# A change to a kernel

A Trainium2 kernel in raw Bass. Each change is traced through the code before it is run; then its result is given, and at the end why.

## The inputs

From the reference program:

~~~python
kernel_name = 'mk_flamingo_gated_d2_seqx_r8_3cb2fe'
~~~

The reference program's inputs, by name, type and shape:

~~~text
x: float32 [4, 256, 256]
ctx_2048: float32 [4, 256, 256]
mask_BxS2_if1: int32 [4, 256]
g_xattn: float32 [2]
g_ffn: float32 [2]
L0_xattn_Wh: float32 [2, 128, 128]
L0_xattn_wg_w: float32 [256, 256]
L0_xattn_wo_w: float32 [256, 256]
L0_xattn_gn_gamma: float32 [256]
L0_xattn_gn_beta: float32 [256]
L0_ffn_router_w: float32 [8, 256]
L0_ffn_gate_w: float32 [8, 176, 256]
L0_ffn_up_w: float32 [8, 176, 256]
L0_ffn_down_w: float32 [8, 256, 176]
L1_xattn_w_q: float32 [256, 256]
L1_xattn_w_k: float32 [64, 256]
L1_xattn_w_v: float32 [64, 256]
L1_xattn_w_o: float32 [256, 256]
L1_xattn_b_o: float32 [256]
L1_ffn_w_gate: float32 [256, 1024]
L1_ffn_w_up: float32 [256, 1024]
L1_ffn_w_down: float32 [1024, 256]
~~~

## The kernel

This version passes the check below. Parts that the changes do not touch are left out, as marked.

~~~python
import numpy as np
import concourse.bass as bass
from concourse import mybir
from contextlib import ExitStack
P = 128
BATCH, SEQ, DIM = 4, 256, 256
TOKENS = BATCH * SEQ
TILES = TOKENS // P
KT = DIM // P
UNIT = 512
UNITS = TOKENS // UNIT
UNIT_TILES = UNIT // P
RET_HEADS, RET_HD = 2, 128
EXPERTS, EXPERT_I = 8, 176
SLOTS = TILES + EXPERTS - 1
SORTED_LOADS = (0, 2, 7)
EXPERT_R = EXPERT_I - P
HEADS, GROUPS, HD = 32, 8, 8
PER_GROUP = HEADS // GROUPS
QUADS = 4
HALVES = GROUPS // QUADS
FFN_I = 1024
FFN_MT = FFN_I // P
FFN_BLOCKS = FFN_I // 4 // P
LEAD = 6
LN_EPS, GN_EPS = 1e-5, 1e-3
MASKED = -float(2.0 ** 100)
DEAD = -3.0e38
def build_program(nc, a, out):
    F32, F32R, BF16, I32 = mybir.dt.float32, mybir.dt.float32r, mybir.dt.bfloat16, mybir.dt.int32
    ALU = mybir.AluOpType
    ACT = mybir.ActivationFunctionType
    AX = mybir.AxisListType.X
    ctx = ExitStack()
    with ctx:
        def sb(name, shape, dt=F32):
            return ctx.enter_context(nc.sbuf_tensor(name, shape, dt))
        sems = {}
        def sem(name):
            if name not in sems:
                sems[name] = ctx.enter_context(nc.semaphore(name))
            return sems[name]
        x_sb = sb("x_sb", [P, TILES, DIM])
        ctxT = sb("ctxT", [P, KT, TOKENS])
        wh = sb("wh", [P, RET_HEADS, RET_HD])
        wg = sb("wg", [P, KT, DIM])
        wo0 = sb("wo0", [P, KT, DIM])
        gamma = sb("gamma", [P, DIM])
        beta = sb("beta", [P, DIM])
        decay = sb("decay", [P, RET_HEADS, 3 * P])
        router = sb("router", [P, KT, EXPERTS])
        e_gu = sb("e_gu", [P, KT, EXPERTS, 2 * EXPERT_I])
        e_down = sb("e_down", [P, EXPERTS, DIM])
        e_down2 = sb("e_down2", [EXPERT_R, EXPERTS, DIM])
        wq = sb("wq", [P, KT, DIM])
        wk = sb("wk", [P, KT, P])
        wv = sb("wv", [P, KT, GROUPS * HD])
        wo1 = sb("wo1", [P, KT, DIM])
        bo = gamma
        f_flat = e_gu[:, :, :, :].rearrange("p t e n -> p (t e n)")
        f_gate = f_flat[:, 0:KT * FFN_I].rearrange("p (t n) -> p t n", t=KT)
        f_up = f_flat[:, KT * FFN_I:2 * KT * FFN_I].rearrange("p (t n) -> p t n", t=KT)
        f_down = e_down[:, :, :]
        gates = sb("gates", [P, 4])
        mask_col = sb("mask_col", [P, TILES], I32)
        ident = sb("ident", [P, P])
# ... lines 67 to 70 left out
        selr = sb("selr", [P, 10 * P], F32R)
        identb = sb("identb", [P, P], BF16)
        causb = sb("causb", [P, 4, P], BF16)
        padselr = sb("padselr", [1, P], F32R)
        padrow = sb("padrow", [1, TOKENS], F32R)
# ... lines 76 to 99 left out
        mx = sb("mx", [P, 2, 2, QUADS, HALVES, PER_GROUP])
        nmx = sb("nmx", [P, 2, 2, 2 * HEADS], F32R)
        nmT = sb("nmT", [2 * HEADS, 2, SEQ], F32R)
        rden = sb("rden", [P, 2, HALVES, QUADS])
        att = sb("att", [P, 2, DIM])
        actT = sb("actT", [P, 2, KT, P])
        region = sb("region", [P, 2, 6144])
        sorted_x = region[:, 0, 0:SLOTS * DIM].rearrange("p (s n) -> p s n", s=SLOTS)
        sorted_y = region[:, 1, 0:SLOTS * DIM].rearrange("p (s n) -> p s n", s=SLOTS)
        own_y = region[:, 0, 3840:5888].rearrange("p (k n) -> p k n", k=TILES)
        xn1 = region[:, 1, 4096:6144].rearrange("p (k n) -> p k n", k=TILES)
        pt0 = [region[:, u, 0:4096].rearrange("p (j h n) -> p j h n", j=QUADS, h=PER_GROUP) for u in range(2)]
        pt1 = [region[:, u, 4096:6144].rearrange("p (j h n) -> p j h n", j=QUADS, h=PER_GROUP) for u in range(2)]
        hs = [region[:, u, 0:4096].rearrange("p (m n) -> p m n", m=FFN_MT) for u in range(2)]
        absh = [region[:, u, 4096:6144].rearrange("p (j n) -> p j n", j=4) for u in range(2)]
        ret = region[:, 0, :]
        kT0 = ret[:, 0:2048].rearrange("p (h n) -> p h n", h=2)
        qT0 = ret[:, 2048:4096].rearrange("p (h n) -> p h n", h=2)
        v0 = ret[:, 4096:6144].rearrange("p (t h n) -> p t h n", t=2, h=2)
        o_sb = region[:, 1, 0:2048].rearrange("p (k n) -> p k n", k=TILES)
        sel_in = region[:, 1, 2048:2048 + 11 * P]
        mask_row = sT[0:1, :, :, :].rearrange("p s t n -> p (s t n)").bitcast(I32)
        amat = sb("amat", [P, RET_HEADS, 4 * P])
        aneg = silu[:, :, 0:3 * P]
        qhi = sb("qhi", [P, 2, HALVES, SEQ], F32R)
        qlo = sb("qlo", [P, 2, HALVES, SEQ], F32R)
        khl = sb("khl", [P, 2, SEQ], F32R)
        qst = sb("qst", [P, 2, HALVES, PER_GROUP, SEQ], F32R)
        kst = sb("kst", [P, 2, HALVES, SEQ], F32R)
        avT = (prod, amat[:, :, :])
        cmps = ctxT[:, :, :].rearrange("p t n -> p (t n)").bitcast(BF16).rearrange("p (c n) -> p c n", n=UNIT)
        cmp1, cmp2, cmp3 = cmps[:, 0:3, :], cmps[:, 3:5, :], cmps[:, 5, :]
        wins = amat[:, :, :].rearrange("p h n -> p (h n)").bitcast(BF16).rearrange("p (c n) -> p c n", n=UNIT)
        x_sorted = nc.dram_tensor("x_sorted", (SLOTS * P, DIM), F32, kind="Internal").ap()
        y_sorted = nc.dram_tensor("y_sorted", (SLOTS * P, DIM), F32, kind="Internal").ap()
        banks = [ctx.enter_context(nc.psum_tensor(f"bank{i}", [P, UNIT], F32)) for i in range(8)]
        KINDS = {"main": (0, 1, 2, 3), "turn": (4, 5), "tok": (6, 7),
                 "max": (0, 1, 2), "exp": (3, 4, 5), "wide": (0, 1, 2, 3, 4, 5),
                 "turn1": (6,), "tok1": (7,), "last": (6, 7)}
        fills, occupant, turns = {}, {}, {}
        def acquire(pe, stage, i, kind):
            n = turns.get(kind, 0)
            turns[kind] = n + 1
            bank = KINDS[kind][n % len(KINDS[kind])]
            if bank in occupant:
                before, m = occupant[bank]
                pe.wait_ge(sem(before + "_taken"), m + 1)
            occupant[bank] = (stage, i)
            fills[stage, i] = banks[bank][:, :]
            return fills[stage, i]
        def filled(eng, stage, i):
            eng.wait_ge(sem(stage + "_ready"), i + 1)
            return fills[stage, i]
        def ready(ins, stage):
            ins.then_inc(sem(stage + "_ready"), 1)
        def taken(ins, stage):
            ins.then_inc(sem(stage + "_taken"), 1)
        def has_taken(eng, stage, i):
            eng.wait_ge(sem(stage + "_taken"), i + 1)
        def made(eng, name, n):
            eng.wait_ge(sem(name), n)
        def score_fill(n):
            q, c = divmod(n, 12)
            return (q, c, 0, slice(0, 4)) if c < 4 else (q, (c - 4) // 2, 1, slice(c % 2 * 2, c % 2 * 2 + 2))
        def weight_fill(n):
            q, c = divmod(n, 12)
            return (q, c // 2, 0, slice(c % 2 * 2, c % 2 * 2 + 2)) if c < 8 else (q, c - 8, 1, slice(0, 4))
        def tile_cols(k):
            return slice(k * P, (k + 1) * P)
        loads = {}
        def load(eng, name, dst, src):
            loads[name] = loads.get(name, 0)
            eng.dma_start(dst, src).then_inc(sem("in_" + name), 16)
        def loaded(eng, name, n=1):
            eng.wait_ge(sem("in_" + name), 16 * n)
        block = ctx.enter_context(nc.Block())
        @block.tensor
        def _(pe):
            def mm(dst, lhsT, rhs, first, last):
                return pe.matmul(dst, lhsT, rhs, start=first, stop=last)
            def ln_turn(layer, k, kind="turn"):
                dst = acquire(pe, f"ln{layer}", k, kind)
                made(pe, f"xn{layer}", k + 1)
                src = xn1[:, k, :] if layer == 1 else xn[:, k % 2, :]
                for t in range(KT):
                    ins = pe.transpose(dst[:, tile_cols(t)], src[:, tile_cols(t)], ident[:, :])
                ready(ins, f"ln{layer}")
            def turn_pair(stage, i, src, kind):
                dst = acquire(pe, stage, i, kind)
                for t in range(KT):
                    ins = pe.transpose(dst[:, tile_cols(t)], src[:, tile_cols(t)], ident[:, :])
                ready(ins, stage)
# ... lines 192 to 230 left out
            def gate(k):
                dst = acquire(pe, "rg", k, "main")
                for t in range(KT):
                    ins = mm(dst[:, 0:DIM], xT[:, t, tile_cols(k)], wg[:, t, :], t == 0, t == KT - 1)
                ready(ins, "rg")
            def project(k):
                dst = acquire(pe, "res0", k, "tok")[:, 0:DIM]
                has_taken(pe, "wyT", k)
                for t in range(KT):
                    ins = mm(dst, actT[:, k % 2, t, :], wo0[:, t, :], t == 0, t == KT - 1)
                ready(ins, "res0")
            def logits(k):
                u, c = divmod(k, UNIT_TILES)
                dst = acquire(pe, "log", u, "main") if c == 0 else fills["log", u]
                cols = slice(c * EXPERTS, (c + 1) * EXPERTS)
                has_taken(pe, "ln1", k)
                for t in range(KT):
                    ins = mm(dst[:, cols], xT[:, t, tile_cols(k)], router[:, t, :], t == 0, t == KT - 1)
                if c == UNIT_TILES - 1:
                    ready(ins, "log")
# ... lines 251 to 276 left out
            def prep(b, one, turn):
                s = b % 2
                seq = slice(b * SEQ, (b + 1) * SEQ)
                for k in (2 * b, 2 * b + 1):
                    ln_turn(2, k, turn)
                dst = acquire(pe, "qp", b, one)
                has_taken(pe, "ln2", 2 * b + 1)
                for q in range(HALVES):
                    for t in range(KT):
                        ins = mm(dst[:, q * SEQ:(q + 1) * SEQ], wq[:, t, tile_cols(q)], xT[:, t, seq], t == 0, t == KT - 1)
                ready(ins, "qp")
                has_taken(pe, "qp", b)
                for q in range(HALVES):
                    for h in range(2):
                        dst = acquire(pe, "qs", 4 * b + 2 * q + h, one)
                        for e in range(2):
                            hg = 2 * h + e
                            mm(dst[:, e * SEQ:(e + 1) * SEQ], selr[:, hg * P:(hg + 1) * P], qhi[:, s, q, :], True, False)
                            ins = mm(dst[:, e * SEQ:(e + 1) * SEQ], selr[:, (4 + hg) * P:(5 + hg) * P], qlo[:, s, q, :], False, True)
                        ready(ins, "qs")
            def keys(b, one):
                s = b % 2
                seq = slice(b * SEQ, (b + 1) * SEQ)
                dst = acquire(pe, "kp", b, one)
                if b == 0:
                    loaded(pe, "w1", 4)
                for t in range(KT):
                    ins = mm(dst[:, 0:SEQ], wk[:, t, :], ctxT[:, t, seq], t == 0, t == KT - 1)
                ready(ins, "kp")
                dst = acquire(pe, "vp", b, one)
                for r in range(2):
                    for t in range(KT):
                        w = GROUPS * HD
                        ins = mm(dst[:, r * w:(r + 1) * w], ctxT[:, t, tile_cols(2 * b + r)], wv[:, t, :], t == 0, t == KT - 1)
                ready(ins, "vp")
                if b == 0:
                    made(pe, "sel_made", 2)
                    made(pe, "padrow_made", 1)
                has_taken(pe, "kp", b)
                for q in range(HALVES):
                    dst = acquire(pe, "ks", 2 * b + q, one)
                    mm(dst[:, 0:SEQ], selr[:, (8 + q) * P:(9 + q) * P], khl[:, s, :], True, False)
                    ready(mm(dst[:, 0:SEQ], padselr[:, :], padrow[:, seq], False, True), "ks")
            def scores(b, n):
                s = b % 2
                q, j, nt, heads = score_fill(n)
                if n == 0:
                    has_taken(pe, "ks", 2 * b + 1)
                    has_taken(pe, "qs", 4 * b + 3)
                    if b == 0:
                        loaded(pe, "caus", 2)
                dst = acquire(pe, "sa", 24 * b + n, "max")
                rows = slice(32 * j, 32 * j + 32)
                w = (nt + 1) * P
                for c, hg in enumerate(range(heads.start, heads.stop)):
                    pe.matmul(dst[:, c * w:(c + 1) * w], qst[rows, s, q, hg, tile_cols(nt)],
                              kst[rows, s, q, 0:w], start=(c == 0), stop=False, skip_group_check=True)
                diagonal = dst.rearrange("p (h m) -> p h m", m=w)[:, :, nt * P:(nt + 1) * P]
                ready(pe.matmul(diagonal, identb[:, :], causb[:, 0:UNIT // w, :], start=False, stop=True,
                                skip_group_check=True), "sa")
            def neg_turn(b, kind):
                s = b % 2
                for nt in range(2):
                    dst = acquire(pe, "nmT", 2 * b + nt, kind)
                    made(pe, "nm_made", 2 * b + nt + 1)
                    ready(pe.transpose(dst[0:2 * HEADS, 0:P], nmx[:, s, nt, :].bitcast(F32), ident[:, :]), "nmT")
            def weights(b, n):
                s = b % 2
                q, j, mt, heads = weight_fill(n)
                if n == 0:
                    made(pe, "max_rows", 16 * 8 * (b + 1))
                dst = acquire(pe, "sb", 24 * b + n, "exp")
                rows = slice(32 * j, 32 * j + 32)
                ready(mm(dst, kst[rows, s, q, tile_cols(mt)], qst[rows, s, q, heads, mt * P:SEQ], True, True), "sb")
            def values(b):
                for q in range(HALVES):
                    made(pe, "causal_done", 8 * b + 4 * q + 4)
                    for nt in range(2):
                        dst = acquire(pe, "av", 4 * b + 2 * q + nt, "wide")
                        has_taken(pe, "vp", b)
                        for mt in range(nt + 1):
                            for j in range(QUADS):
                                rhs = pt0[q][:, j, :, tile_cols(nt)] if mt == 0 else pt1[q][:, j, :, :]
                                ins = pe.matmul(dst[32 * j:32 * j + 32, :], vaug[:, 2 * b + mt, 4 * q + j, :], rhs,
                                                start=(mt == 0), stop=(mt == nt), skip_group_check=True)
                        ready(ins, "av")
            def finish(b, n):
                nt, c = divmod(n, 6)
                i = 2 * b + nt
                if c < PER_GROUP:
                    f = 4 * i + c
                    dst = acquire(pe, "avT", f, "turn1")
                    if c == 0:
                        has_taken(pe, "av", 4 * b + 2 + nt)
                    for q in range(HALVES):
                        ins = pe.transpose(dst[:, tile_cols(q)], avT[nt][:, q, c * P:(c + 1) * P], ident[:, :])
                    ready(ins, "avT")
                elif c == PER_GROUP:
                    has_taken(pe, "avT", 4 * i + 3)
                    turn_pair("atT", i, att[:, i % 2, :], "turn1")
                else:
                    dst = acquire(pe, "res2", i, "tok1")[:, 0:DIM]
                    has_taken(pe, "atT", i)
                    for t in range(KT):
                        ins = mm(dst, actT[:, i % 2, t, :], wo1[:, t, :], t == 0, t == KT - 1)
                    ready(ins, "res2")
            keys(0, "main")
            keys(1, "main")
            def slot_turn(i):
                if i in SORTED_LOADS:
                    made(pe, f"sorted_loaded{SORTED_LOADS.index(i)}", 16)
                turn_pair("sx", i, sorted_x[:, i, :], "turn")
            def slot_gate_up(i):
                expert = pe.value_load(slot_expert[0:1, i:i + 1], min_val=0, max_val=EXPERTS - 1)
                dst = acquire(pe, "sg", i, "main")[:, 0:2 * EXPERT_I]
                has_taken(pe, "sx", i)
                for t in range(KT):
                    ins = mm(dst, sT[:, i % 2, t, :], e_gu[:, t, bass.ds(expert, 1), :].rearrange("p e n -> p (e n)"),
                             t == 0, t == KT - 1)
                ready(ins, "sg")
                return expert
            def slot_act_turn(i):
                dst = acquire(pe, "sa_t", i, "turn")
                has_taken(pe, "sg", i)
                pe.transpose(dst[:, 0:P], sact[:, i % 2, 0:P], ident[:, :])
                ready(pe.transpose(dst[0:EXPERT_R, P:2 * P], sact[:, i % 2, P:EXPERT_I], ident[:, :]), "sa_t")
            def slot_down(i, expert):
                dst = acquire(pe, "sy", i, "tok")[:, 0:DIM]
                has_taken(pe, "sa_t", i)
                one = bass.ds(expert, 1)
                mm(dst, sT[:, 2 + i % 2, 0, :], e_down[:, one, :].rearrange("p e n -> p (e n)"), True, False)
                ready(mm(dst, sT[0:EXPERT_R, 2 + i % 2, 1, :], e_down2[:, one, :].rearrange("p e n -> p (e n)"), False, True), "sy")
            made(pe, "slots_made", 1)
            loaded(pe, "e", 4)
            slot_turn(0)
            slot_turn(1)
            expert = [slot_gate_up(0)]
            for i in range(SLOTS + 1):
                if i + 2 < SLOTS:
                    slot_turn(i + 2)
                if i + 1 < SLOTS:
                    expert.append(slot_gate_up(i + 1))
                if i >= 1:
                    slot_down(i - 1, expert[i - 1])
                if i < SLOTS:
                    slot_act_turn(i)
            prep(0, "main", "turn")
            for n in range(24):
                scores(0, n)
            neg_turn(0, "turn")
            for b in range(BATCH):
                if b + 1 < BATCH:
                    prep(b + 1, "wide", "turn1")
                    if b >= 1:
                        keys(b + 1, "wide")
                for n in range(-LEAD, 24):
                    if b + 1 < BATCH and n + LEAD < 24:
                        scores(b + 1, n + LEAD)
                    if n >= 0:
                        weights(b, n)
                        if b >= 1 and n % 2 == 1:
                            finish(b - 1, n // 2)
                if b + 1 < BATCH:
                    neg_turn(b + 1, "turn1")
                values(b)
            def gate_up(g, j):
                u, blk = divmod(g, FFN_BLOCKS)
                us = slice(u * UNIT, (u + 1) * UNIT)
                c = j * 2 * P + blk * P
                for stage, w in (("fg", f_gate), ("fu", f_up)):
                    dst = acquire(pe, stage, 4 * g + j, "wide")
                    for t in range(KT):
                        ins = mm(dst, w[:, t, c:c + P], xT[:, t, us], t == 0, t == KT - 1)
                    ready(ins, stage)
            def down(k, kind, tiles):
                u, c = k // UNIT_TILES, (k % UNIT_TILES) * P
                dst = (acquire(pe, "res3", k, kind) if tiles.start == 0 else fills["res3", k])[:, 0:DIM]
                for m in tiles:
                    ins = mm(dst, hs[u][:, m, c:c + P], f_down[:, m, :], m == 0, m == FFN_MT - 1)
                if tiles.stop == FFN_MT:
                    ready(ins, "res3")
            for k in range(UNIT_TILES):
                ln_turn(3, k, "turn1")
            has_taken(pe, "ln3", UNIT_TILES - 1)
            loaded(pe, "f", 3)
            for n in range(8):
                gate_up(n // 4, n % 4)
                for c in range(2 * n, min(2 * n + 2, 12)):
                    finish(BATCH - 1, c)
            for k in range(UNIT_TILES, TILES):
                ln_turn(3, k, "turn1")
            has_taken(pe, "ln3", TILES - 1)
            for j in range(4):
# ... lines 470 to 482 left out
        def _(sp):
# ... lines 484 to 507 left out
            sp.dma_start(x_sorted.rearrange("(s p) n -> p s n", p=P),
                         zero[:, :].unsqueeze(1).to_broadcast([P, SLOTS, DIM])).then_inc(sem("sorted_zeroed"), 16)
            for t in range(KT):
                load(sp, "e", e_gu[:, t, :, :], a["e_gu"][:, t, :, :])
# ... lines 512 to 544 left out
        def _(pool):
            pool.memset(zero[:, :], 0.0).then_inc(sem("zero_set"), 1)
            pool.memset(power[:, :], -0.5).then_inc(sem("power_set"), 1)
            pool.memset(vaug[:, :, :, :], 1.0).then_inc(sem("ones_set"), 1)
            pool.memset(amat[:, :, :], 1.0).then_inc(sem("a_set"), 1)
            made(pool, "power_set", 1)
            chain = [0]
            def inverse_std(layer, k, eps):
                made(pool, f"mv{layer}", k + 1)
                pool.tensor_scalar(veps[:, layer, k:k + 1], mv[:, layer, k, 1:2], eps, None, ALU.add)\
                    .then_inc(sem("veps"), 1)
                chain[0] += 1
                made(pool, "veps", chain[0])
                pool.tensor_tensor(out=rstd[:, layer, k:k + 1], in0=veps[:, layer, k:k + 1],
                                   in1=power[:, :], op=ALU.pow).then_inc(sem(f"rstd{layer}"), 1)
            for k in range(TILES):
                inverse_std(0, k, LN_EPS)
            for k in range(TILES + 4):
                if k < TILES:
                    inverse_std(4, k, GN_EPS)
                if k >= 4:
                    inverse_std(1, k - 4, LN_EPS)
            made(pool, "placed", 1)
            made(pool, "sorted_zeroed", 16)
            for k in range(TILES):
                pool.indirect_dma_start(x_sorted, bass.IndirectOffsetOnAxis(ap=place[:, k:k + 1], axis=0),
                                        xn1[:, k, :], None).then_inc(sem("tokens_sorted"), 16)
            made(pool, "tokens_sorted", 16 * TILES)
            made(pool, "y_stored", 16 * SLOTS)
            for k in range(TILES):
                pool.indirect_dma_start(own_y[:, k, :], None, y_sorted,
                                        bass.IndirectOffsetOnAxis(ap=place[:, k:k + 1], axis=0))\
                    .then_inc(sem(f"y_back{k // 2}"), 16)
            for k in range(TILES):
                inverse_std(2, k, LN_EPS)
            for b in range(BATCH):
                for q in range(HALVES):
                    for n in range(4):
                        js = slice(n % 2 * 2, n % 2 * 2 + 2)
                        made(pool, "sb_taken", 24 * b + 12 * q + (4, 8, 10, 12)[n])
                        block = pt0[q][:, js, :, 0:P] if n < 2 else pt1[q][:, js, :, :]
                        pool.affine_select(out=block, in_=block, compare_op=ALU.is_ge, fill=0.0, base=0,
                                           pattern=[[0, 2], [0, PER_GROUP], [1, P]], channel_multiplier=-1)\
                            .then_inc(sem("causal_done"), 1)
                if b >= 1:
                    for k in (2 * b - 2, 2 * b - 1):
                        inverse_std(3, k, LN_EPS)
            for k in (TILES - 2, TILES - 1):
                inverse_std(3, k, LN_EPS)
        @block.scalar
        def _(act):
            def ln_turn(layer, k):
                src = filled(act, f"ln{layer}", k)
                taken(act.activation(xT[:, :, tile_cols(k)], src[:, 0:DIM].rearrange("p (t n) -> p t n", t=KT), ACT.Copy),
                      f"ln{layer}")
            for i in range(4):
                u, h = divmod(i, RET_HEADS)
                taken(act.activation(kT0[:, h, u * UNIT:(u + 1) * UNIT], filled(act, "rk", i), ACT.Copy), "rk")
            for k in range(TILES):
                ln_turn(0, k)
            for i in range(4):
                h, u = divmod(i, UNITS)
                taken(act.activation(qT0[:, h, u * UNIT:(u + 1) * UNIT], filled(act, "rq", i), ACT.Copy), "rq")
            loaded(act, "gates", 2)
            act.activation(tg[:, :], gates[:, :], ACT.Tanh).then_inc(sem("tanh"), 1)
            for k in range(TILES):
                b, t = divmod(k, 2)
                src = filled(act, "rv", k)[:, 0:256].rearrange("p (h n) -> p h n", h=2)
                taken(act.activation(v0[:, t, :, b * P:(b + 1) * P], src, ACT.Copy), "rv")
            for i in range(4):
                st, h = divmod(i, 2)
                dst = o_sb[:, st:TILES:2, h * P:(h + 1) * P]
                taken(act.activation(dst, filled(act, "ro", i).rearrange("p (b e) -> p b e", b=BATCH), ACT.Copy), "ro")
            loaded(act, "sel", 3)
            act.activation(selr[:, :], sel_in[:, 0:10 * P], ACT.Copy).then_inc(sem("sel_made"), 1)
            act.activation(padselr[:, :], sel_in[0:1, 10 * P:11 * P], ACT.Copy).then_inc(sem("sel_made"), 1)
            for k in range(TILES + 3):
                if k < TILES:
                    src = filled(act, "wyT", k)
                    if k >= 2:
                        act.wait_ge(sem("res0_ready"), k - 1)
                    taken(act.activation(actT[:, k % 2, :, :], src[:, 0:DIM].rearrange("p (t n) -> p t n", t=KT),
                                         ACT.Copy), "wyT")
                if k >= 3:
# ... lines 629 to 631 left out
            def keys(b):
                s = b % 2
                src = filled(act, "kp", b)
                if b >= 2:
                    act.wait_ge(sem("ks_ready"), 2 * b - 2)
                act.activation(khl[:, s, :], src[:, 0:SEQ], ACT.Copy).then_inc(sem("k_high"), 1)
                src = filled(act, "vp", b)[:, 0:2 * GROUPS * HD].rearrange("p (k g d) -> p k g d", k=2, g=GROUPS)
                if b == 0:
                    made(act, "ones_set", 1)
                for t in range(2):
                    ins = act.activation(vaug[:, 2 * b + t, :, 0:HD], src[:, t, :, :], ACT.Copy)
                taken(ins, "vp")
                for q in range(HALVES):
                    src = filled(act, "ks", 2 * b + q)[:, 0:SEQ]
                    if b >= 2:
                        act.wait_ge(sem("sb_ready"), 24 * (b - 1))
                    taken(act.activation(kst[:, s, q, :], src, ACT.Identity, bias=small_c[:, 1:2]), "ks")
            def prep(b):
                for k in (2 * b, 2 * b + 1):
                    ln_turn(2, k)
                s = b % 2
                src = filled(act, "qp", b).rearrange("p (q n) -> p q n", q=HALVES)
                if b >= 2:
                    act.wait_ge(sem("qs_ready"), 4 * b - 4)
                act.activation(qhi[:, s, :, :], src, ACT.Copy).then_inc(sem("q_high"), 1)
                for q in range(HALVES):
                    for h in range(2):
                        src = filled(act, "qs", 4 * b + 2 * q + h).rearrange("p (h n) -> p h n", h=2)
                        if b >= 2:
                            act.wait_ge(sem("sb_ready"), 24 * (b - 1))
                        taken(act.activation(qst[:, s, q, 2 * h:2 * h + 2, :], src, ACT.Identity,
                                             bias=small_c[:, 0:1]), "qs")
            keys(0)
            keys(1)
            def slot_turn(i):
                src = filled(act, "sx", i)[:, 0:DIM].rearrange("p (t n) -> p t n", t=KT)
                if i >= 2:
                    act.wait_ge(sem("sg_ready"), i - 1)
                taken(act.activation(sT[:, i % 2, :, :], src, ACT.Copy), "sx")
            def slot_silu(i):
                src = filled(act, "sg", i)[:, 0:EXPERT_I]
                if i >= 2:
                    has_taken(act, "sg", i - 2)
                act.activation(silu[:, i % 2, 0:EXPERT_I], src, ACT.Silu).then_inc(sem("silu_made"), 1)
# ... lines 676 to 679 left out
            for i in range(SLOTS):
# ... lines 681 to 688 left out
                taken(act.activation(sT[0:EXPERT_R, 2 + i % 2, 1, :], src[0:EXPERT_R, P:2 * P], ACT.Copy), "sa_t")
            def neg_turn(b):
                if b >= 2:
                    act.wait_ge(sem("max_rows"), 16 * 8 * (b - 1))
                for nt in range(2):
                    src = filled(act, "nmT", 2 * b + nt)[0:2 * HEADS, 0:P]
                    taken(act.activation(nmT[:, b % 2, tile_cols(nt)], src, ACT.Copy), "nmT")
            def exponentials(b, n):
                q, j, mt, heads = weight_fill(n)
                src = filled(act, "sb", 24 * b + n)
                if n == 0 and b == 0:
                    made(act, "padcol_made", 1)
                    made(act, "x2", TILES)
                if n == 0 and b >= 1:
                    act.wait_ge(sem("av_ready"), 4 * b)
                dst = pt0[q][:, j, heads, :] if mt == 0 else pt1[q][:, j, :, :]
                key = 2 * b + mt
                taken(act.activation(dst, src.rearrange("p (h n) -> p h n", n=SEQ - mt * P), ACT.Exp,
                                     bias=padcol[:, key:key + 1], scale=float(HD) ** -0.5), "sb")
            def value_turn(b):
                for q in range(HALVES):
                    for nt in range(2):
                        src = filled(act, "av", 4 * b + 2 * q + nt)
                        if b >= 1:
                            act.wait_ge(sem("avT_ready"), 8 * (b - 1) + 4 * nt + 4)
                        taken(act.activation(avT[nt][:, q, :], src, ACT.Copy), "av")
            def finish(b, n):
                nt, c = divmod(n, 6)
                i = 2 * b + nt
                if c == PER_GROUP:
                    src = filled(act, "atT", i)[:, 0:DIM]
                    if i >= 2:
                        act.wait_ge(sem("res2_ready"), i - 1)
                    taken(act.activation(actT[:, i % 2, :, :], src.rearrange("p (t n) -> p t n", t=KT), ACT.Copy), "atT")
            prep(0)
            neg_turn(0)
            for b in range(BATCH):
                if b + 1 < BATCH:
                    prep(b + 1)
                    if b >= 1:
                        keys(b + 1)
                for n in range(24):
                    exponentials(b, n)
                    if b >= 1 and n % 2 == 1:
                        finish(b - 1, n // 2)
                if b + 1 < BATCH:
                    neg_turn(b + 1)
                value_turn(b)
            def magnitude(i):
                g, j = divmod(i, 4)
                has_taken(act, "fu", i)
                if g >= 2 and j == 0:
                    act.wait_ge(sem("compared"), 3 * (g - 1))
                u, blk = divmod(g, FFN_BLOCKS)
                act.activation(absh[g % 2][:, j, :], hs[u][:, 4 * blk + j, :], ACT.Abs).then_inc(sem("abs_made"), 1)
            for k in range(UNIT_TILES):
                ln_turn(3, k)
            for i in range(4 * FFN_BLOCKS * UNITS):
                if i == 8:
# ... lines 748 to 750 left out
                if i >= 2:
                    has_taken(act, "fu", i - 2)
                taken(act.activation(silu[:, i % 2, :], src, ACT.Silu), "fg")
                for c in range(2 * i, min(2 * i + 2, 12)):
                    finish(BATCH - 1, c)
                if i >= 1:
                    magnitude(i - 1)
            magnitude(4 * FFN_BLOCKS * UNITS - 1)
        @block.vector
        def _(dve):
            stats_done = [0]
            def stat(layer, k, src):
                stats_done[0] += 1
                dve.bn_stats(stats[:, layer, k, :], src).then_inc(sem("stats"), 1)
                made(dve, "stats", stats_done[0])
                dve.bn_aggr(mv[:, layer, k, :], stats[:, layer, k, :]).then_inc(sem(f"mv{layer}"), 1)
            def norm(layer, k):
                made(dve, f"rstd{layer}", k + 1)
                if k >= 2:
                    dve.wait_ge(sem(f"ln{layer}_ready"), k - 1)
                elif layer:
                    dve.wait_ge(sem(f"ln{layer - 1}_ready"), TILES - 1 + k)
                dst = xn1[:, k, :] if layer == 1 else xn[:, k % 2, :]
                dve.tensor_scalar(dst, x_sb[:, k, :], mv[:, layer, k, 0:1], rstd[:, layer, k:k + 1],
                                  ALU.subtract, ALU.mult).then_inc(sem(f"xn{layer}"), 1)
# ... lines 776 to 795 left out
            def residual(stage, k, g):
                dve.scalar_tensor_tensor(out=x_sb[:, k, :], in0=filled(dve, stage, k)[:, 0:DIM], scalar=tg[:, g:g + 1],
                                         in1=x_sb[:, k, :], op0=ALU.mult, op1=ALU.add)\
                   .then_inc(sem(stage + "_taken"), 1)
# ... lines 800 to 805 left out
            def gn_center(k):
                made(dve, "mv4", k + 1)
                dve.scalar_tensor_tensor(out=o_sb[:, k, :], in0=o_sb[:, k, :], scalar=mv[:, 4, k, 0:1], in1=gamma[:, :],
                                         op0=ALU.subtract, op1=ALU.mult).then_inc(sem("gn_z"), 1)
            def gn_scale(k):
                made(dve, "rstd4", k + 1)
                made(dve, "gn_z", k + 1)
                dve.scalar_tensor_tensor(out=o_sb[:, k, :], in0=o_sb[:, k, :], scalar=rstd[:, 4, k:k + 1], in1=beta[:, :],
                                         op0=ALU.mult, op1=ALU.add).then_inc(sem("gn_y"), 1)
# ... lines 815 to 843 left out
            def step(ins):
                steps[0] += 1
                ins.then_inc(sem("routing"), 1)
                dve.wait_ge(sem("routing"), steps[0])
            def each(v, n, axis=2):
                shape = [P, v.shape[1], n] if axis == 2 else [P, n, v.shape[1]]
                return v.unsqueeze(axis).to_broadcast(shape)
# ... lines 851 to 890 left out
            step(dve.tensor_scalar(r_s[:, 11, :], r_s[:, 5, :], tg[:, 2:3], None, ALU.mult))
            def key_low(b):
                s = b % 2
                made(dve, "k_high", b + 1)
                src = filled(dve, "kp", b)[64:128, 0:SEQ]
                taken(dve.tensor_tensor(out=khl[64:128, s, :], in0=src, in1=khl[64:128, s, :].bitcast(F32),
                                        op=ALU.subtract), "kp")
            key_low(0)
            key_low(1)
            def slot_product(i):
                src = filled(dve, "sg", i)[:, EXPERT_I:2 * EXPERT_I]
                made(dve, "silu_made", i + 1)
                if i >= 2:
                    dve.wait_ge(sem("sa_t_ready"), i - 1)
                taken(dve.tensor_tensor(out=sact[:, i % 2, :], in0=src, in1=silu[:, i % 2, 0:EXPERT_I], op=ALU.mult), "sg")
            slot_product(0)
            for i in range(SLOTS + 1):
                if i + 1 < SLOTS:
                    slot_product(i + 1)
                if i >= 1:
                    taken(dve.tensor_copy(sorted_y[:, i - 1, :], filled(dve, "sy", i - 1)[:, 0:DIM]), "sy")
            def expert_residual(k):
                dve.wait_ge(sem(f"y_back{k // 2}"), 32)
                dve.scalar_tensor_tensor(out=x_sb[:, k, :], in0=own_y[:, k, :], scalar=r_s[:, 11, k:k + 1],
                                         in1=x_sb[:, k, :], op0=ALU.mult, op1=ALU.add).then_inc(sem("x2"), 1)
                made(dve, "x2", k + 1)
                stat(2, k, x_sb[:, k, :])
            def low_parts(b):
                s = b % 2
                made(dve, "q_high", b + 1)
                src = filled(dve, "qp", b).rearrange("p (q n) -> p q n", q=HALVES)
                if b >= 2:
                    dve.wait_ge(sem("qs_ready"), 4 * b - 4)
                taken(dve.tensor_tensor(out=qlo[:, s, :, :], in0=src, in1=qhi[:, s, :, :].bitcast(F32),
                                        op=ALU.subtract), "qp")
            def row_maxima(b, n):
                q, j, nt, heads = score_fill(n)
                src = filled(dve, "sa", 24 * b + n).rearrange("p (h m) -> p h m", m=(nt + 1) * P)
                taken(dve.reduce_max(mx[:, b % 2, nt, j, q, heads], src, AX), "sa")
            def negate(b):
                s = b % 2
                has_taken(dve, "sa", 24 * b + 23)
                if b >= 2:
                    dve.wait_ge(sem("nmT_ready"), 2 * (b - 1))
                for nt in range(2):
                    m = mx[:, s, nt, :, :, :].rearrange("p j q h -> p (j q h)")
                    dve.tensor_scalar(nmx[:, s, nt, 0:HEADS], m, -1.0, None, ALU.mult).then_inc(sem("nm_high"), 1)
                    made(dve, "nm_high", 2 * b + nt + 1)
                    dve.scalar_tensor_tensor(out=nmx[:, s, nt, HEADS:2 * HEADS], in0=m, scalar=-1.0,
                                             in1=nmx[:, s, nt, 0:HEADS].bitcast(F32), op0=ALU.mult,
                                             op1=ALU.subtract).then_inc(sem("nm_made"), 1)
            def finish(b, n):
                nt, c = divmod(n, 6)
                i = 2 * b + nt
                if c == 0 and i >= 2:
                    dve.wait_ge(sem("atT_ready"), i - 1)
                if c < PER_GROUP:
                    o = att[:, i % 2, :].rearrange("p (q j h d) -> p h q j d", q=HALVES, j=QUADS, h=PER_GROUP)
                    f = 4 * i + c
                    src = filled(dve, "avT", f)[:, 0:2 * P].rearrange("p (q j r) -> p q j r", q=HALVES, j=QUADS)
                    dve.reciprocal(rden[:, f % 2, :, :], src[:, :, :, HD]).then_inc(sem("rden_made"), 1)
                    made(dve, "rden_made", f + 1)
                    taken(dve.tensor_tensor(out=o[:, c, :, :, :], in0=src[:, :, :, 0:HD],
                                            in1=rden[:, f % 2, :, :].unsqueeze(3).to_broadcast([P, HALVES, QUADS, HD]),
                                            op=ALU.mult), "avT")
                elif c > PER_GROUP:
                    residual("res2", i, 1)
                    has_taken(dve, "res2", i)
                    dve.tensor_tensor(out=x_sb[:, i, :], in0=x_sb[:, i, :], in1=bo_t[:, :], op=ALU.add)\
                       .then_inc(sem("x3"), 1)
                    made(dve, "x3", i + 1)
                    stat(3, i, x_sb[:, i, :])
# ... lines 963 to 965 left out
            def prep(b):
                for k in (2 * b, 2 * b + 1):
                    norm(2, k)
                low_parts(b)
            expert_residual(0)
            expert_residual(1)
            prep(0)
            for n in range(24):
                row_maxima(0, n)
                if n % 4 == 3:
                    expert_residual(n // 4 + 2)
            negate(0)
            for b in range(BATCH):
                if b + 1 < BATCH:
                    prep(b + 1)
                    if b >= 1:
                        key_low(b + 1)
                for n in range(-LEAD, 24):
                    if b + 1 < BATCH and n + LEAD < 24:
                        row_maxima(b + 1, n + LEAD)
                    if b >= 1 and n >= 0 and n % 2 == 1:
                        finish(b - 1, n // 2)
                if b + 1 < BATCH:
                    negate(b + 1)
            def sparsify(g, step):
                u, blk = divmod(g, FFN_BLOCKS)
                m = absh[g % 2]
                if step == 0:
                    made(dve, "abs_made", 4 * g + 4)
                    if g >= 1:
                        made(dve, "hs_made", 4 * g)
                    dve.tensor_tensor(out=cmp1[:, :, :], in0=m[:, 0:3, :], in1=m[:, 1:4, :], op=ALU.is_ge)\
                       .then_inc(sem("compared"), 1)
                    dve.tensor_tensor(out=cmp2[:, :, :], in0=m[:, 0:2, :], in1=m[:, 2:4, :], op=ALU.is_ge)\
                       .then_inc(sem("compared"), 1)
                    dve.tensor_tensor(out=cmp3[:, :], in0=m[:, 0, :], in1=m[:, 3, :], op=ALU.is_ge)\
                       .then_inc(sem("compared"), 1)
                elif step == 1:
                    made(dve, "compared", 3 * g + 3)
                    dve.tensor_tensor(out=wins[:, 0:2, :], in0=cmp1[:, 0:2, :], in1=cmp2[:, :, :], op=ALU.add)\
                       .then_inc(sem("wins"), 1)
                    dve.tensor_tensor(out=wins[:, 2, :], in0=cmp1[:, 2, :], in1=cmp2[:, 0, :], op=ALU.subtract)\
                       .then_inc(sem("wins"), 1)
                    dve.tensor_tensor(out=wins[:, 3, :], in0=cmp1[:, 2, :], in1=cmp2[:, 1, :], op=ALU.add)\
                       .then_inc(sem("wins"), 1)
                    made(dve, "wins", 7 * g + 3)
                    dve.tensor_tensor(out=wins[:, 0, :], in0=wins[:, 0, :], in1=cmp3[:, :], op=ALU.add)\
                       .then_inc(sem("wins"), 1)
                    dve.tensor_tensor(out=wins[:, 1, :], in0=wins[:, 1, :], in1=cmp1[:, 0, :], op=ALU.subtract)\
                       .then_inc(sem("wins"), 1)
                    dve.tensor_tensor(out=wins[:, 2, :], in0=wins[:, 2, :], in1=cmp1[:, 1, :], op=ALU.subtract)\
                       .then_inc(sem("wins"), 1)
                    dve.tensor_tensor(out=wins[:, 3, :], in0=wins[:, 3, :], in1=cmp3[:, :], op=ALU.add)\
                       .then_inc(sem("wins"), 1)
                else:
                    if step == 2:
                        made(dve, "wins", 7 * g + 7)
                    for j in (2 * step - 4, 2 * step - 3):
                        op, least = ((ALU.is_ge, 2.0), (ALU.is_ge, 1.0), (ALU.is_ge, 0.0), (ALU.is_le, 1.0))[j]
                        h = hs[u][:, 4 * blk + j, :]
                        dve.scalar_tensor_tensor(out=h, in0=wins[:, j, :], scalar=least, in1=h,
                                                 op0=op, op1=ALU.mult).then_inc(sem("hs_made"), 1)
# ... lines 1028 to 1049 left out
def shape_constants():
# ... lines 1051 to 1055 left out
    D = np.where(low[None], gam[:, None, None] ** np.where(low, expo, 0)[None], 0).astype(f)
    Dn = D / np.sqrt(D.sum(axis=-1, dtype=f))[:, None, :] / np.sqrt(f(RET_HD))
    G = Dn.transpose(0, 2, 1)
    decay = np.concatenate([G[:, :P, :], G[:, P:, P:]], axis=2).transpose(1, 0, 2)
# ... lines 1060 to 1081 left out
    caus = np.tile(later, (1, 4)).astype(f)
# ... lines 1083 to 1085 left out
def kernel(**inputs):
# ... lines 1087 to 1091 left out
    def by_rows(w):
        return w.reshape(w.shape[0] // P, P, w.shape[1]).transpose(1, 0, 2)
    def everywhere(v):
        return _np.broadcast_to(v[None, :], (P, v.shape[0]))
# ... lines 1096 to 1128 left out
    args = {n[3:-5]: nc.dram_tensor(n, v.shape, _mybir.dt.from_np(v.dtype), kind="ExternalInput").ap()
            for n, v in arrays.items()}
    out = nc.dram_tensor("out_0_dram", (TILES, P, DIM), _mybir.dt.float32, kind="ExternalOutput").ap()
# ... lines 1132 to 1135 left out
~~~

## The check

Each version is built for the chip and then run in the instruction-level simulator with its race detector on. The run must end, and the outputs must be finite and agree with the reference within bounds. A version can fail by a data race, a semaphore race, a deadlock, NaN or inf, wrong values, a read of memory that it has not written, or a refusal by the build. The simulator fills memory that was never written with NaN and refuses most reads of bytes that still belong to an earlier tile.

## Change 1, to the kernel above

~~~diff
--- before.py
+++ after.py
@@ -23,6 +23,7 @@
 FFN_MT = FFN_I // P
 FFN_BLOCKS = FFN_I // 4 // P
 LEAD = 6
+NEGATE_AT = 21
 LN_EPS, GN_EPS = 1e-5, 1e-3
 MASKED = -float(2.0 ** 100)
 DEAD = -3.0e38
@@ -42,16 +43,11 @@
             return sems[name]
         x_sb = sb("x_sb", [P, TILES, DIM])
         ctxT = sb("ctxT", [P, KT, TOKENS])
-        wh = sb("wh", [P, RET_HEADS, RET_HD])
-        wg = sb("wg", [P, KT, DIM])
-        wo0 = sb("wo0", [P, KT, DIM])
         gamma = sb("gamma", [P, DIM])
         beta = sb("beta", [P, DIM])
-        decay = sb("decay", [P, RET_HEADS, 3 * P])
         router = sb("router", [P, KT, EXPERTS])
         e_gu = sb("e_gu", [P, KT, EXPERTS, 2 * EXPERT_I])
         e_down = sb("e_down", [P, EXPERTS, DIM])
-        e_down2 = sb("e_down2", [EXPERT_R, EXPERTS, DIM])
         wq = sb("wq", [P, KT, DIM])
         wk = sb("wk", [P, KT, P])
         wv = sb("wv", [P, KT, GROUPS * HD])
@@ -126,6 +122,16 @@
         khl = sb("khl", [P, 2, SEQ], F32R)
         qst = sb("qst", [P, 2, HALVES, PER_GROUP, SEQ], F32R)
         kst = sb("kst", [P, 2, HALVES, SEQ], F32R)
+        with ExitStack() as early:
+            def brief(name, shape):
+                return early.enter_context(nc.sbuf_tensor(name, shape, F32))
+            wh = brief("wh", [P, RET_HEADS, RET_HD])
+            decay = brief("decay", [P, RET_HEADS, 3 * P])
+            wg = brief("wg", [P, KT, DIM])
+            wo0 = brief("wo0", [P, KT, DIM])
+            e_down2 = brief("e_down2", [EXPERT_R, EXPERTS, DIM])
+        kblk_all = sb("kblk", [P, 2, HALVES, QUADS, SEQ], F32R)
+        kblk = [[kblk_all[:, s, q, :, :] for q in range(HALVES)] for s in range(2)]
         avT = (prod, amat[:, :, :])
         cmps = ctxT[:, :, :].rearrange("p t n -> p (t n)").bitcast(BF16).rearrange("p (c n) -> p c n", n=UNIT)
         cmp1, cmp2, cmp3 = cmps[:, 0:3, :], cmps[:, 3:5, :], cmps[:, 5, :]
@@ -319,20 +325,17 @@
                     ready(mm(dst[:, 0:SEQ], padselr[:, :], padrow[:, seq], False, True), "ks")
             def scores(b, n):
                 s = b % 2
-                q, j, nt, heads = score_fill(n)
+                q, hg, nt, quads = score_fill(n)
                 if n == 0:
-                    has_taken(pe, "ks", 2 * b + 1)
+                    made(pe, "blocks_made", 2 * QUADS * (b + 1))
                     has_taken(pe, "qs", 4 * b + 3)
                     if b == 0:
                         loaded(pe, "caus", 2)
-                dst = acquire(pe, "sa", 24 * b + n, "max")
-                rows = slice(32 * j, 32 * j + 32)
-                w = (nt + 1) * P
-                for c, hg in enumerate(range(heads.start, heads.stop)):
-                    pe.matmul(dst[:, c * w:(c + 1) * w], qst[rows, s, q, hg, tile_cols(nt)],
-                              kst[rows, s, q, 0:w], start=(c == 0), stop=False, skip_group_check=True)
-                diagonal = dst.rearrange("p (h m) -> p h m", m=w)[:, :, nt * P:(nt + 1) * P]
-                ready(pe.matmul(diagonal, identb[:, :], causb[:, 0:UNIT // w, :], start=False, stop=True,
+                dst = acquire(pe, "sa", 24 * b + n, "max").rearrange("p (j m) -> p j m", m=(nt + 1) * P)
+                pe.matmul(dst, qst[:, s, q, hg, tile_cols(nt)], kblk[s][q][:, quads, 0:(nt + 1) * P],
+                          start=True, stop=False, skip_group_check=True)
+                diagonal = dst[:, :, nt * P:(nt + 1) * P]
+                ready(pe.matmul(diagonal, identb[:, :], causb[:, 0:diagonal.shape[1], :], start=False, stop=True,
                                 skip_group_check=True), "sa")
             def neg_turn(b, kind):
                 s = b % 2
@@ -346,8 +349,7 @@
                 if n == 0:
                     made(pe, "max_rows", 16 * 8 * (b + 1))
                 dst = acquire(pe, "sb", 24 * b + n, "exp")
-                rows = slice(32 * j, 32 * j + 32)
-                ready(mm(dst, kst[rows, s, q, tile_cols(mt)], qst[rows, s, q, heads, mt * P:SEQ], True, True), "sb")
+                ready(mm(dst, kblk[s][q][:, j, tile_cols(mt)], qst[:, s, q, heads, mt * P:SEQ], True, True), "sb")
             def values(b):
                 for q in range(HALVES):
                     made(pe, "causal_done", 8 * b + 4 * q + 4)
@@ -427,8 +429,6 @@
             for b in range(BATCH):
                 if b + 1 < BATCH:
                     prep(b + 1, "wide", "turn1")
-                    if b >= 1:
-                        keys(b + 1, "wide")
                 for n in range(-LEAD, 24):
                     if b + 1 < BATCH and n + LEAD < 24:
                         scores(b + 1, n + LEAD)
@@ -436,8 +436,10 @@
                         weights(b, n)
                         if b >= 1 and n % 2 == 1:
                             finish(b - 1, n // 2)
-                if b + 1 < BATCH:
-                    neg_turn(b + 1, "turn1")
+                    if n == NEGATE_AT and b + 1 < BATCH:
+                        neg_turn(b + 1, "turn1")
+                if b + 2 < BATCH:
+                    keys(b + 2, "wide")
                 values(b)
             def gate_up(g, j):
                 u, blk = divmod(g, FFN_BLOCKS)
@@ -570,12 +572,38 @@
                 pool.indirect_dma_start(x_sorted, bass.IndirectOffsetOnAxis(ap=place[:, k:k + 1], axis=0),
                                         xn1[:, k, :], None).then_inc(sem("tokens_sorted"), 16)
             made(pool, "tokens_sorted", 16 * TILES)
+            def clear_blocks(s):
+                for q in range(HALVES):
+                    pool.memset(kblk[s][q].bitcast(F32), 0.0).then_inc(sem("blocks_clear"), 1)
+            def spread_keys(b):
+                s = b % 2
+                has_taken(pool, "ks", 2 * b + 1)
+                if b < 2:
+                    made(pool, "blocks_clear", HALVES * (b + 1))
+                else:
+                    made(pool, "sb_ready", 24 * (b - 1))
+                for q in range(HALVES):
+                    for j in range(QUADS):
+                        rows = slice(32 * j, 32 * j + 32)
+                        pool.tensor_copy(kblk[s][q][rows, j, :], kst[rows, s, q, :])\
+                            .then_inc(sem("blocks_made"), 1)
+                made(pool, "blocks_made", 2 * QUADS * (b + 1))
+            made(pool, "res0_ready", TILES)
+            made(pool, "rs_taken", RET_HEADS)
+            clear_blocks(0)
+            spread_keys(0)
             made(pool, "y_stored", 16 * SLOTS)
             for k in range(TILES):
                 pool.indirect_dma_start(own_y[:, k, :], None, y_sorted,
                                         bass.IndirectOffsetOnAxis(ap=place[:, k:k + 1], axis=0))\
                     .then_inc(sem(f"y_back{k // 2}"), 16)
-            for k in range(TILES):
+            for k in range(2):
+                inverse_std(2, k, LN_EPS)
+            for n in range(TILES // 2):
+                made(pool, f"y_back{n}", 32)
+            clear_blocks(1)
+            spread_keys(1)
+            for k in range(2, TILES):
                 inverse_std(2, k, LN_EPS)
             for b in range(BATCH):
                 for q in range(HALVES):
@@ -586,6 +614,9 @@
                         pool.affine_select(out=block, in_=block, compare_op=ALU.is_ge, fill=0.0, base=0,
                                            pattern=[[0, 2], [0, PER_GROUP], [1, P]], channel_multiplier=-1)\
                             .then_inc(sem("causal_done"), 1)
+                if b + 2 < BATCH:
+                    made(pool, "causal_done", 2 * QUADS * (b + 1))
+                    spread_keys(b + 2)
                 if b >= 1:
                     for k in (2 * b - 2, 2 * b - 1):
                         inverse_std(3, k, LN_EPS)
@@ -644,7 +675,7 @@
                 for q in range(HALVES):
                     src = filled(act, "ks", 2 * b + q)[:, 0:SEQ]
                     if b >= 2:
-                        act.wait_ge(sem("sb_ready"), 24 * (b - 1))
+                        made(act, "blocks_made", 2 * QUADS * (b - 1))
                     taken(act.activation(kst[:, s, q, :], src, ACT.Identity, bias=small_c[:, 1:2]), "ks")
             def prep(b):
                 for k in (2 * b, 2 * b + 1):
@@ -725,14 +756,14 @@
             for b in range(BATCH):
                 if b + 1 < BATCH:
                     prep(b + 1)
-                    if b >= 1:
-                        keys(b + 1)
                 for n in range(24):
                     exponentials(b, n)
                     if b >= 1 and n % 2 == 1:
                         finish(b - 1, n // 2)
-                if b + 1 < BATCH:
-                    neg_turn(b + 1)
+                    if n == NEGATE_AT and b + 1 < BATCH:
+                        neg_turn(b + 1)
+                if b + 2 < BATCH:
+                    keys(b + 2)
                 value_turn(b)
             def magnitude(i):
                 g, j = divmod(i, 4)
@@ -924,9 +955,9 @@
                 taken(dve.tensor_tensor(out=qlo[:, s, :, :], in0=src, in1=qhi[:, s, :, :].bitcast(F32),
                                         op=ALU.subtract), "qp")
             def row_maxima(b, n):
-                q, j, nt, heads = score_fill(n)
-                src = filled(dve, "sa", 24 * b + n).rearrange("p (h m) -> p h m", m=(nt + 1) * P)
-                taken(dve.reduce_max(mx[:, b % 2, nt, j, q, heads], src, AX), "sa")
+                q, hg, nt, quads = score_fill(n)
+                src = filled(dve, "sa", 24 * b + n).rearrange("p (j m) -> p j m", m=(nt + 1) * P)
+                taken(dve.reduce_max(mx[:, b % 2, nt, quads, q, hg], src, AX), "sa")
             def negate(b):
                 s = b % 2
                 has_taken(dve, "sa", 24 * b + 23)
@@ -978,15 +1009,15 @@
             for b in range(BATCH):
                 if b + 1 < BATCH:
                     prep(b + 1)
-                    if b >= 1:
-                        key_low(b + 1)
                 for n in range(-LEAD, 24):
                     if b + 1 < BATCH and n + LEAD < 24:
                         row_maxima(b + 1, n + LEAD)
+                        if n + LEAD == 23:
+                            negate(b + 1)
                     if b >= 1 and n >= 0 and n % 2 == 1:
                         finish(b - 1, n // 2)
-                if b + 1 < BATCH:
-                    negate(b + 1)
+                if b + 2 < BATCH:
+                    key_low(b + 2)
             def sparsify(g, step):
                 u, blk = divmod(g, FFN_BLOCKS)
                 m = absh[g % 2]
~~~

### Trace

1. Diff inventory, in order.
   - `NEGATE_AT = 21` is added.
   - `wh`, `wg`, `wo0`, `decay` and `e_down2` move into the inner `early` stack, which closes. `kblk` [P,2,2,4,256] F32R is then allocated.
   - `scores` uses one matmul over 128 rows, with quads in the free dimension. `weights` uses `kblk` blocks.
   - PE: `keys(b+2)` now sits between the fill loop and `values(b)`, and `neg_turn(b+1)` at n=21.
   - Pool: `clear_blocks` and `spread_keys` are added, with semaphores `blocks_clear` and `blocks_made`. `inverse_std(2,…)` is split into 2 and 6.
   - ACT: the `kst` reuse wait becomes `blocks_made`, and `keys`/`neg_turn` move as on PE.
   - DVE: `row_maxima` is re-indexed, `negate` moves inside the loop, and `key_low(b+2)` follows the loop.

2. Space, per partition. `wh` 2·128·4=1024, `decay` 2·384·4=3072, `wg` 2048, `wo0` 2048, `e_down2` 8·256·4=8192: total 16384. `kblk` is 2·2·4·256·4=16384, so the total does not grow. If the freed range is reused in order, `kblk[0]` (8192 bytes) covers `wh`, `decay`, `wg` and `wo0`, and `kblk[1]` covers `e_down2`. The five names are still used by instructions traced later, so the sharing must be ordered in time.

3. Is slot 0 cleared while an old tensor is still read? Before `clear_blocks(0)`, Pool runs `made(pool, "res0_ready", TILES)` and `made(pool, "rs_taken", RET_HEADS)`. `project(7)` is the last reader of `wo0`, and its last matmul raises `res0_ready` to 8. Earlier matmuls on `wg` and `wh` complete before it, since the Trainium skill's TensorE page states matmuls start and complete in program order. `decay` is a [2, 384] table, and 384 fp32 fit one bank, so one `rs` fill per head, hence 2 takings, is consistent. The `rs` lines are left out, so this count cannot be checked further.

4. Is slot 1 cleared while `e_down2` is read? `slot_down` reads it and raises `sy_ready`. DVE copies the result into `sorted_y`, which leads to the stores that Pool awaits with `made(pool, "y_stored", 16 * SLOTS)`. The `y_back0..3` waits at 32 come on top. `clear_blocks(1)` follows both, so all 15 slots have finished.

5. Counts on Pool. `clear_blocks(0)` gives `blocks_clear` 2, and `spread_keys(0)` waits for 2·1=2. `clear_blocks(1)` gives 4, and the wait is 4. The GPSIMD page warns that consecutive Pool instructions are no barrier between cores; these waits order memset before copy. Each spread makes 2·4=8 copies, so `blocks_made` goes 8, 16, 24, 32, and Pool waits at each batch end. The waits in `scores` are 8, 16, 24, 32. A threshold cannot be met by another batch's increments.

6. Reuse of `kblk` and `kst`. `spread_keys(2)` waits for `sb_ready` ≥24, so all of `weights(0)` and the earlier `scores(0)` have read slot 0. `spread_keys(3)` waits for 48. Only diagonal blocks are rewritten, and the zeros remain. Pool reads `kst` only after `ks_taken` ≥ 2b+2. ACT rewrites slot 0 for b=2 after `blocks_made` ≥8, meaning spread 0 has ended; b=3 uses 16. The printed PE readers of `kst` are gone, which closes the replaced `sb_ready` wait.

7. Do the scores keep their values? For c=0..3, `score_fill` gives `hg`=c, nt=0 and four quads: 4·128=512 columns. For c=4..11 it gives `hg`=(c-4)//2, nt=1 and two quads: 2·256=512. Block j of `kblk` has nonzeros only on rows 32j..32j+31, so a 128-row product equals the old 32-row one. All `qst` rows are written by the 128-partition activation, so the extra products are finite times zero. `diagonal` has 4 or 2 blocks, matching the causal rhs. The bank is started once and then accumulated. `mx[:, b % 2, nt, quads, q, hg]` follows the declared order (quad, half, head), so the consumer of `mx` sees the old layout.

8. Do the maximum rows reach `qst` too soon? `neg_turn(1)` stands at n=21 of b=0. `scores(1,23)` is issued at n=17. DVE's `negate(1)` follows `row_maxima(1,23)` and waits for all 24 `sa` takings, so rows derived from it follow every score read of that slot. The DMA itself is left out; `weights` still waits for `max_rows` 128·(b+1).

9. Could the moved turns deadlock over bank 6? At b=1, n=21, PE runs `weights(1,21)`, `finish(0,10)` (an `atT` fill), then `neg_turn(2)`. ACT runs `exponentials(1,21)`, takes that `atT`, then runs `neg_turn(2)`. The second `nmT` fill waits for the first taking, which ACT makes next. The orders agree.

10. Keys. After the loop of b=0, PE fills `kp` and `vp` for b=2. ACT, past exponential 23, writes `khl` and takes `vp`. DVE, past `negate(1)`, runs `key_low(2)` and takes `kp`. PE then fills `ks`, and ACT takes it once `blocks_made` ≥8. The wide banks held `sa` and `sb` fills that DVE and ACT have already taken. `values(0)` needs `causal_done` 8, which Pool issues before it waits for `ks_taken` 6 in `spread_keys(2)`. No cycle forms. For b=1 the numbers are `causal_done` 16 and `ks_taken` 8; `scores(3)` at b=2 needs `blocks_made` 32, supplied then.

11. Early Pool order: does `spread_keys(0)` before `y_stored` starve the experts? It needs `ks_taken` 2, from `keys(0)`, which PE issues before the slots. `inverse_std(2,0..1)` still serves `prep(0)`; the other six follow `spread_keys(1)`, which needs only `keys(1)`, also early. DVE's later expert residuals do not hold that wait.

12. Operands. Pool touches only SBUF here, and its copies start at partitions 0, 32, 64, 96 on both sides. The memset writes an F32 view of an F32R tensor with zeros, while the copies write F32R. Zero is the same value in either form. The Trainium skill does not say whether a build check objects to the F32 view, so some doubt remains.

13. Weighing. No certain fault was found. The riskiest new access is the memset of `kblk[0]` over `wh`, `decay`, `wg` and `wo0`. It is closed by the `res0_ready` wait for 8 and, subject to the unprinted `rs` lines, by `rs_taken` 2. The remaining risk is the build's view of the zero fill. The forecast is a pass.

Verdict before the run: it passes the check (chance of passing: 80 in 100).

### Result

The version passed the check.

## Why change 1 passed

A near version failed with a data race:

~~~text
RaceCondition: Serialization hazard (Pool instruction with Q7 core 0 reading SBUF partitions 32-47 then Pool instruction with Q7 core 2 reading SBUF partitions 32-47): the earlier instruction is Pool instruction #73 and engine Pool is only synchronized with Pool instructions through #67 when the current instruction issues; two Q7 cores both reading, or both writing, the same 16 SBUF partitions at the same time can corrupt data and hang the Pool engine (seen on trn2 hardware). Make the Pool engine wait for the earlier instruction's completion before it issues the current one.
Earlier instruction:
[cut]
~~~

From that version to this one:

~~~diff
--- before.py
+++ after.py
@@ -588,4 +588,5 @@
                         pool.tensor_copy(kblk[s][q][rows, j, :], kst[rows, s, q, :])\
                             .then_inc(sem("blocks_made"), 1)
+                made(pool, "blocks_made", 2 * QUADS * (b + 1))
             made(pool, "res0_ready", TILES)
             made(pool, "rs_taken", RET_HEADS)
@@ -599,5 +600,6 @@
             for k in range(2):
                 inverse_std(2, k, LN_EPS)
-            made(pool, "sy_taken", SLOTS)
+            for n in range(TILES // 2):
+                made(pool, f"y_back{n}", 32)
             clear_blocks(1)
             spread_keys(1)
@@ -614,4 +616,5 @@
                             .then_inc(sem("causal_done"), 1)
                 if b + 2 < BATCH:
+                    made(pool, "causal_done", 2 * QUADS * (b + 1))
                     spread_keys(b + 2)
                 if b >= 1:
~~~

The place most likely to break is Pool's own order. A copy in `spread_keys` on `rows = slice(32 * j, 32 * j + 32)` starts at partition 32j, and the Q7 cores count from the operand's start, so for j=1 core 0 reads partitions 32-47. A Pool instruction starting at partition 0 serves those with core 2.

The message forbids two cores both reading, or both writing, the same 16 partitions with no wait between. The near version lacked the closing `made(pool, "blocks_made", 2 * QUADS * (b + 1))`. Pool was synchronized through #67 when #73 was still open. These numbers fit the second memset of a clear (#67, covered by `blocks_clear`) and the sixth copy, q=1, j=1 (#73). The later instruction is not named.

The closing wait ends all eight copies first. The other two edits bear on the opposite direction: the `y_back` waits end the gathers before `spread_keys(1)`, though the message shows no fault there, and `made(pool, "causal_done", 2 * QUADS * (b + 1))` for the full-height `affine_select`s before `spread_keys(b + 2)`, whose `ks_taken` and `sb_ready` waits do not cover them. Versions lacking just one of those were not run.

On a chip. No chip run of this version is shown, and a pass in the simulator leaves that open.

The trace in hindsight. The forecast was right. Step 5 decided it in part: it cites the warning about Pool cores, counts 8, 16, 24, 32 and finds the wait that ends each spread. It used the warning only for memset before copy. It did not see that a copy starting at partition 32 changes which core serves partitions 32-47, so steps 4 and 10 mention `y_back` and `causal_done` for other purposes.

Step 3 rested partly on unprinted `rs` lines and step 8 on the unprinted DMA of the maximum rows. The pass settles for the simulator those doubts and step 12's doubt about the F32 memset view.

To carry over. When a change adds Pool compute instructions that start at a partition other than 0, check for a wait on Pool's own completion between them and neighbouring Pool instructions that start elsewhere and touch the same partitions, in both directions.
